# A change to a kernel

A Trainium2 kernel in raw Bass. Each change is traced through the code before it is run; then its result is given, and at the end why.

## The inputs

From the reference program:

~~~python
kernel_name = 'mk_adaln_ffn_d1_seqx_r2_ff45a4'
~~~

The reference program's inputs, by name, type and shape:

~~~text
x: float32 [32, 128, 2048]
cond_128: float32 [32, 128]
fside_S_0: float32 [128]
L0_cond_weight: float32 [128, 32, 9]
L0_cond_c_weight: float32 [128, 128]
L0_ffn_gate: float32 [8, 16]
L0_ffn_kernel: float32 [2048, 2048]
L0_ffn_bias: float32 [2048]
L0_ffn_lora_A: float32 [16, 32, 2048]
L0_ffn_lora_B: float32 [16, 2048, 32]
L0_ffn_lora_A_shared: float32 [32, 2048]
L0_ffn_lora_B_shared: float32 [2048, 32]
~~~

## The kernel

This version passes the check below. Parts that the changes do not touch are left out, as marked.

~~~python
from contextlib import ExitStack
import concourse.bass as bass
from concourse import mybir
F32 = mybir.dt.float32
F32R = mybir.dt.float32r
ALU = mybir.AluOpType
AX_X = mybir.AxisListType.X
P = 128
NS, CH, L = 32, 128, 2048
GR, TAPS = 4, 9
GC = CH // GR
S4 = 4
WIN = 16
HALF = L // 2
NCH = WIN // 2
XW = P + 2
NB, RANK, NL = 8, 32, 16
R2 = 2 * RANK
R8 = P // NL
RK = RANK // R8
NP = NS // 2
SLOTS = 11
NU = 7 * NP
NV = NS
LORA_PHASES = (1, 4, 5, 6)
AX_PHASES = (0, 1, 3, 4)
EARLY_SPLIT = {5: 0, 8: 1, 11: 2}
STAGE_AT = {2: (0,), 3: (1,), 4: (2, 3), 6: (4,), 9: (5,), 12: (6,)}
TAPS_OF = [(2, 1, 1, 0, 12, 0), (5, 0, 2, 0, 4, 12), (3, 2, 1, 0, 12, 4), (1, 0, 1, 4, 12, 0), (4, 3, 1, 0, 8, 8),
           (0, 3, 0, 8, 12, 0)]
GROUPS = (2, 0, 3, 1)
def build(nc, x, cond, conv_bias, conv_w, c_weight, gate, W, ffn_bias, lora_A, lora_B, lora_As, lora_Bs, out):
    def dram(name, shape, dt=F32):
        return nc.dram_tensor(name, shape, dt, kind="Internal").ap()
    ctx_d = dram("ctx_d", (NS, CH))
    mixed_A = dram("mixed_A", (2, P, NB, RK, NCH * R8))
    mixed_B = dram("mixed_B", (NB * R8, RK, L))
    shared_B = dram("shared_B", (RANK, L))
    part_1 = dram("part_1", (NP, P, P))
# ... lines 40 to 42 left out
    axs_d = dram("axs_d", (NP, P, 2, P))
    T4_d, T5_d, T6_d, T7_d = (dram(n, (NCH, P, HALF)) for n in ("T4", "T5", "T6", "T7"))
    A11_d, A12_d, A22_d = (dram(n, (NP, P, HALF)) for n in ("A11", "A12", "A22"))
    S1_d, S3_d, S4_d = (dram(n, (NP, P, HALF)) for n in ("S1", "S3", "S4"))
    E1_d, U2_d, U3_d, U4_d = (dram(n, (NP, P, HALF)) for n in ("E1", "U2", "U3", "U4"))
    with ExitStack() as ctx:
        def sb(name, shape, dt=F32):
            return ctx.enter_context(nc.sbuf_tensor(name, shape, dt))
        def sem(name):
            return ctx.enter_context(nc.semaphore(name))
# ... lines 53 to 80 left out
        G = sb("G", [P, NB, R8])
        acc = ctx.enter_context(nc.psum_tensor("acc", [P, 2, 2, 512], F32))
        cps = ctx.enter_context(nc.psum_tensor("cps", [P, 4, 512], F32))
        W_v = W.rearrange("(w t) (c m) -> c t w m", t=WIN, m=HALF)
        B11, B12 = W_v[0, 0:NCH], W_v[1, 0:NCH]
        B21, B22 = W_v[0, NCH:WIN], W_v[1, NCH:WIN]
        T_SRC = [B11, B21, T6_d, T7_d, T4_d, T5_d, B22]
        a_in_order = a_raw[:].rearrange("p (k c r) -> p c k r", k=RK, c=NCH)
        y_buf = [y_t[:, b] for b in range(2)]
        acc_flat = [acc[:, b].rearrange("p a n -> p (a n)") for b in range(2)]
# ... lines 91 to 95 left out
        s1_buf = g[:, 4]
        s2_buf = b_raw[:]
        ax_ps = cps[:, 3, 0:2 * P]
        ax_words = ax_hl[:].bitcast(F32)
# ... lines 100 to 116 left out
        b_turn = b_raw[:, 0:512]
        lora_B_perm = b_raw[:, 512:1024].rearrange("p (k n) -> p k n", k=RK)
        b_stage = b_raw[0:NB * R8, 512:1024]
        conv_w_in = sem("conv_w_in")
# ... lines 121 to 123 left out
        la_in = [sem("la_in0"), sem("la_in1")]
        la_used = sem("la_used")
        amix_act = sem("amix_act")
        amix_dve = sem("amix_dve")
# ... lines 128 to 162 left out
        bmix_out = sem("bmix_out")
        form_in = sem("form_in")
        form_done = sem("form_done")
        form_out = sem("form_out")
        t_in = [sem(f"t_in{k}") for k in range(4)]
        w_hi_ready = sem("w_hi_ready")
# ... lines 169 to 174 left out
        x0_lo = sem("x0_lo")
        xq_act = sem("xq_act")
        xq_dve = sem("xq_dve")
        x_hi_ready = sem("x_hi_ready")
        x_lo_ready = sem("x_lo_ready")
        cb_in = [sem("cb_in0"), sem("cb_in1")]
        conv_done = sem("conv_done")
        y_evac = sem("y_evac")
        yc_out = [sem("yc_out0"), sem("yc_out1")]
        a1_in = [sem("a1_in0"), sem("a1_in1")]
        s1_ready = sem("s1_ready")
        s2_ready = sem("s2_ready")
        s3_ready = sem("s3_ready")
        s4_ready = sem("s4_ready")
        s_out = [sem(f"s_out{i}") for i in range(3)]
        y_in = [sem("y_in0"), sem("y_in1")]
        y_hi_ready = sem("y_hi_ready")
        y_lo_ready = sem("y_lo_ready")
        a_in = sem("a_in")
        as_hi_ready = sem("as_hi_ready")
        a_hi_ready = sem("a_hi_ready")
        a_lo_ready = sem("a_lo_ready")
        ax_done = sem("ax_done")
        ax_upper = sem("ax_upper")
        ax_both = sem("ax_both")
        ax_sum = sem("ax_sum")
        ax_ready = sem("ax_ready")
        ax_hi_ready = sem("ax_hi_ready")
        ax_lo_ready = sem("ax_lo_ready")
        part_out = sem("part_out")
        axp_in = sem("axp_in")
        axs_out = [sem("axs_out0"), sem("axs_out1")]
        ax1_out = sem("ax1_out")
        ax1_in = sem("ax1_in")
        axd_ready = sem("axd_ready")
        axd_hi_ready = sem("axd_hi_ready")
        axd_lo_ready = sem("axd_lo_ready")
        axd_out = sem("axd_out")
        axs_in = [sem("axs_in0"), sem("axs_in1")]
        b_in = sem("b_in")
        bsh_in = sem("bsh_in")
        b_hi_ready = sem("b_hi_ready")
        b_lo_ready = sem("b_lo_ready")
        main_done = sem("main_done")
        lora_done = sem("lora_done")
        evac_act = sem("evac_act")
        evac_dve = sem("evac_dve")
        evac_u = sem("evac_u")
        stage_in = [sem("stage_in0"), sem("stage_in1")]
        stage_out = [sem("stage_out0"), sem("stage_out1")]
        xres_in = [sem("xres_in0"), sem("xres_in1")]
        pre_added = sem("pre_added")
        u2_in = [sem("u2_in0"), sem("u2_in1")]
        u4_out = [sem("u4_out0"), sem("u4_out1")]
        def x_split_wait(eng, v):
            if v == 0:
                eng.wait_ge(x0_lo, GR)
            else:
                eng.wait_ge(x_lo_ready, 2 * v)
        def has_conv(u):
            return u < NU and u // NP in (0, 2)
        def conv_index(u):
            return u % NP + (NP if u // NP == 2 else 0)
        def conv_sample(v):
            return 2 * (v % NP) + v // NP
        def y_index(u):
            return u - NP if u // NP == 1 else u - 2 * NP
        def lora_index(u):
            return LORA_PHASES.index(u // NP) * NP + u % NP
        def ax_index(u):
            return AX_PHASES.index(u // NP) * NP + u % NP
        def final_index(u):
            return (NP if u // NP == 4 else 0) + u % NP
        def part_index(u):
            return (NP if u // NP == 3 else 0) + u % NP
        def b_index(u):
            return lora_index(u) // 2
        def in_lora(u):
            return 0 <= u < NU and u // NP in LORA_PHASES
        def in_ax(u):
            return 0 <= u < NU and u // NP in AX_PHASES
        def early(u):
            return 0 <= u < NU and u // NP in (0, 2, 3)
        block = ctx.enter_context(nc.Block())
        @block.sync
        def _(sp):
            def load_x(v):
                if v == 1:
                    sp.wait_ge(q0_act, GR)
                    sp.wait_ge(q0_dve, GR)
                else:
                    sp.wait_ge(xq_act, v - 1)
                    sp.wait_ge(xq_dve, v - 1)
                if v == NP:
                    sp.wait_ge(bias_ready, 1)
                sp.dma_start(x_raw[:], x[conv_sample(v)]).then_inc(x_in, 16)
            def load_ctx(v):
                if v >= 2:
                    sp.wait_ge(y_evac, 4 * (v - 1))
                n = conv_sample(v)
                sp.dma_start(ctx_bias[:, v % 2, :], ctx_d[n:n + 1, :].to_broadcast([P, CH])).then_inc(cb_in[v % 2], 16)
            def load_lora_A(k):
                if k >= 2:
                    sp.wait_ge(la_used, k - 1)
                sp.dma_start(la_raw[k % 2], lora_A[:, k * R8:(k + 1) * R8, :]).then_inc(la_in[k % 2], 16)
            def load_lora_B(q):
                sp.dma_start(lora_B_raw.rearrange("p (n r) -> p n r", r=RANK),
                             lora_B.rearrange("n (q p) r -> q p n r", p=P)[q]).then_inc(lb_raw_in, 16)
            def load_t(f, c):
                k = NCH * f + c
                if k >= 4:
                    sp.wait_ge(w_lo_ready, k - 3)
                if f == 2 and c == 0:
                    sp.wait_ge(form_out, 64 * NCH)
                sp.dma_start(st[:, k % 4], T_SRC[f][c]).then_inc(t_in[k % 4], 16)
            def load_forming(j):
                if j == 0:
                    sp.wait_ge(la_used, RK)
                else:
                    sp.wait_ge(form_out, 64 * j)
                for i, quarter in enumerate((B11, B12, B21, B22)):
                    sp.dma_start(g[:, 2 + i], quarter[j]).then_inc(form_in, 16)
            def store_formed(j):
                for i, (buf, dst) in enumerate(((5, T7_d), (3, T5_d), (2, T6_d), (4, T4_d))):
                    sp.wait_ge(form_done, 4 * j + i + 1)
                    sp.dma_start(dst[j], g[:, buf]).then_inc(form_out, 16)
            def forming(u):
                if 2 <= u <= NCH + 1:
                    store_formed(u - 2)
                if 1 <= u <= NCH:
                    load_forming(u - 1)
            def load_a(u):
                f, b = u // NP, u % NP // 2
                if ax_index(u) >= 1:
                    sp.wait_ge(a_lo_ready, ax_index(u) // 2)
                sp.dma_start(a_raw[:], mixed_A[1 if f in (1, 4) else 0][:, b].rearrange("p k n -> p (k n)")
                             ).then_inc(a_in, 16)
            def load_y(u):
                f, p, b = u // NP, u % NP, u % 2
                if f == 1:
                    sp.wait_ge(yc_out[1], 16 * (p + 1))
                    if p < 2:
                        sp.wait_ge(form_out, 64 * NCH)
                elif f == 3:
                    sp.wait_ge(s_out[1], 16 * (NP if p < 2 else p + 1))
                    if p < 2:
                        sp.wait_ge(s_out[2], 16 * NP)
                elif f == 4:
                    sp.wait_ge(yc_out[1], 16 * (NP + p + 1))
                elif f == 5:
                    sp.wait_ge(s_out[0], 16 * (p + 1))
                if u - 2 >= NP and (f != 3 or p >= 2):
                    sp.wait_ge(y_lo_ready, u - 1)
                src = {1: A12_d, 3: S3_d, 4: A22_d, 5: S1_d, 6: S4_d}[f]
                sp.dma_start(y_in_buf[b], src[p]).then_inc(y_in[b], 16)
            def load_stage(u):
                f, p, b = u // NP, u % NP, u % 2
                sp.wait_ge(stage_out[b], 16 * (u // 2))
                if f == 6:
                    sp.wait_ge(u4_out[p % 2], 16 * (p // 2 + 1))
                src = {1: E1_d, 2: E1_d, 3: U2_d, 4: U3_d, 5: U3_d, 6: U4_d}[f]
                sp.dma_start(stage[b], src[p]).then_inc(stage_in[b], 16)
            def load_xres(u):
                f, p, b = u // NP, u % NP, u % 2
                n = lora_index(u)
                if n >= 2:
                    sp.wait_ge(pre_added, n - 1)
                else:
                    sp.wait_ge(form_out, 64 * NCH)
                if f == 4 and p == 0:
                    sp.wait_ge(s_out[0], 16 * NP)
                sample = 2 * p + (1 if f in (4, 5) else 0)
                cols = slice(0, HALF) if f in (1, 4) else slice(HALF, L)
                sp.dma_start(xres[b], x[sample][:, cols]).then_inc(xres_in[b], 16)
            def load_b(u):
                f, b = u // NP, u % NP // 2
                n = b_index(u)
                cols = slice(0, HALF) if f in (1, 4) else slice(HALF, L)
                if n >= 1:
                    sp.wait_ge(b_lo_ready, n)
                if f == 1 and b == 0:
                    sp.wait_ge(bmix_out, 16 * NP)
                    sp.wait_ge(bs_out, 64)
                if f == 4 and b == 0:
                    sp.wait_ge(y_lo_ready, 3 * NP)
                    sp.wait_ge(s4_ready, NP)
                for rows in (0, R2):
                    sp.dma_start(b_raw[rows:rows + RANK, :], mixed_B.rearrange("(b r) k m -> b k r m", b=NB)[b][:, :, cols]
                                 ).then_inc(b_in, 16)
                if b == 0 and f != 6:
                    for rows in (RANK, R2 + RANK):
                        sp.dma_start(b_raw[rows:rows + RANK, :], shared_B[:, cols]).then_inc(bsh_in, 16)
            def load_bias(half):
                if half == 0:
                    sp.wait_ge(xq_act, NP - 1)
                    sp.wait_ge(xq_dve, NP - 1)
                else:
                    sp.wait_ge(xq_act, NV - 1)
                    sp.wait_ge(xq_dve, NV - 1)
                row = ffn_bias.rearrange("(a m) -> a m", a=1)[:, half * HALF:(half + 1) * HALF]
                for rows in (R2, R2 + RANK):
                    sp.dma_start(x_raw[rows:rows + 1, 0:HALF], row).then_inc(bias_in, 16)
            def load_sums(u):
                p = u % NP
                for i, src in enumerate((A11_d, A12_d)):
                    if p == 0:
                        sp.wait_ge(yc_out[i], 16 * NP)
                        sp.wait_ge(y_lo_ready, 2 * NP)
                    else:
                        sp.wait_ge(s_out[1 + i], 16 * p)
                    sp.dma_start(g[:, 2 + i], src[p]).then_inc(a1_in[i], 16)
            def store_stage(u):
                f, p, b = u // NP, u % NP, u % 2
                if f == 0:
                    sp.wait_ge(evac_act, u + 1)
                else:
                    sp.wait_ge(evac_dve, u - NP + 1)
                dst = {0: E1_d[p], 1: out[2 * p][:, 0:HALF], 2: U2_d[p], 3: U3_d[p], 4: out[2 * p + 1][:, 0:HALF],
                       5: out[2 * p + 1][:, HALF:L], 6: out[2 * p][:, HALF:L]}[f]
                sp.dma_start(dst, stage[b]).then_inc(stage_out[b], 16)
            def store_mixed_A(k):
                for h in range(2):
                    sp.wait_ge(amix_act if h == 0 else amix_dve, k + 1)
                    sp.dma_start(mixed_A[h][:, :, k, :], a_stage[k % 2][:, h]).then_inc(amix_out[k % 2], 16)
            def store_part(u):
                sp.wait_ge(ax_ready, ax_index(u) + 1)
                sp.dma_start((part_1 if u // NP == 0 else part_2)[u % NP], ax[:]).then_inc(part_out, 16)
            def store_y(v):
                sp.wait_ge(y_evac, 4 * (v + 1))
                if v < NP:
                    sp.dma_start(A11_d[v], g[:, 0]).then_inc(yc_out[0], 16)
                    sp.dma_start(A12_d[v], g[:, 1]).then_inc(yc_out[1], 16)
                else:
                    sp.dma_start(A22_d[v - NP], g[:, 1]).then_inc(yc_out[1], 16)
            sp.dma_start(b_raw[:, 0:GC * TAPS], conv_w.rearrange("o i k -> o (i k)")).then_inc(conv_w_in, 16)
            sp.dma_start(cw_raw, c_weight).then_inc(small_in, 16)
            sp.dma_start(cond_raw, cond).then_inc(small_in, 16)
            sp.dma_start(bias_bc, conv_bias.rearrange("(a o) -> a o", a=1).to_broadcast([NS, CH])).then_inc(small_in, 16)
            sp.dma_start(gate_sb[:], gate).then_inc(small_in, 16)
            sp.dma_start(As_raw, lora_As).then_inc(as_raw_in, 16)
            for c in range(4):
                load_t(0, c)
            load_lora_A(0)
            sp.wait_ge(ctx_ready, 1)
            sp.dma_start(ctx_d, ctx_sum).then_inc(ctx_out, 16)
            sp.wait_ge(ctx_out, 16)
            load_ctx(0)
            load_ctx(1)
            load_x(1)
            for c in range(4, NCH):
                load_t(0, c)
            sp.wait_ge(as_done, 1)
            load_lora_A(1)
            load_lora_B(0)
            store_y(0)
            store_mixed_A(0)
            load_lora_A(2)
            load_x(2)
            load_ctx(2)
            store_mixed_A(1)
            load_lora_A(3)
            store_y(1)
            load_x(3)
            store_mixed_A(2)
            store_mixed_A(3)
            for b in range(2):
                sp.wait_ge(amix_out[b], 16 * RK)
            load_a(0)
            for u in range(1, NU):
                f, p = u // NP, u % NP
                pu, pf = u - 1, (u - 1) // NP
                if u >= 2 and pf in (0, 3):
                    store_part(pu)
                if pf == 1:
                    sp.wait_ge(ax_ready, ax_index(pu) + 1)
                    sp.dma_start(ax_first[pu % NP], ax[:]).then_inc(ax1_out, 16)
                if f == 2:
                    for i, (ready, buf, dst) in enumerate(((s1_ready, 4, S1_d), (s3_ready, 2, S3_d), (s4_ready, 3, S4_d))):
                        sp.wait_ge(ready, p + 1)
                        sp.dma_start(dst[p], g[:, buf]).then_inc(s_out[i], 16)
                for w in {3 * NP - 2: (), 3 * NP - 1: (3 * NP, 3 * NP + 1)}.get(u, (u + 2,)):
                    if w < NU and w // NP in (1, 3, 4, 5, 6):
                        load_y(w)
                if f in (2, 3):
                    load_stage(u)
                if f in LORA_PHASES:
                    load_xres(u)
                if u >= 2 and in_ax(u + 1) and (u + 1) % 2 == 0:
                    load_a(u + 1)
                if f in (1, 3, 4):
                    n = {1: 0, 3: NP, 4: 2 * NP}[f] + p
                    sp.wait_ge(part_out, 16 * ((NP if f == 4 else 0) + p + 1))
                    if n >= 1:
                        sp.wait_ge(ax_ready, NP + n)
                    sp.dma_start(ax_prev[:], (part_2 if f == 4 else part_1)[p]).then_inc(axp_in, 16)
                if f in (5, 6):
                    sp.wait_ge(lora_done, lora_index(u) - 1)
                    if f == 5:
                        sp.wait_ge(axs_out[u % 2], 16 * (NP // 2))
                    else:
                        sp.wait_ge(axd_out, 16 * NP)
                    sp.dma_start(ax_words[:, u % 2], (axs_2 if f == 5 else axs_d)[p]).then_inc(axs_in[u % 2], 16)
                if f == 5:
                    if p >= 2:
                        sp.wait_ge(u4_out[p % 2], 16 * (p // 2))
                    else:
                        sp.wait_ge(s3_ready, NP)
                        sp.wait_ge(s1_ready, NP)
                        sp.wait_ge(yc_out[1], 16 * NV)
                    sp.dma_start(u2_buf[u % 2], U2_d[p]).then_inc(u2_in[u % 2], 16)
                if f < 1:
                    sp.wait_ge(bmix_done, u)
                    load_lora_B(u)
                    sp.wait_ge(bmix_copied, u)
                    sp.dma_start(mixed_B.rearrange("p k (q m) -> q p k m", m=P)[u - 1],
                                 b_stage.rearrange("p (k m) -> p k m", k=RK)).then_inc(bmix_out, 16)
                if u == NP - 1:
                    sp.wait_ge(y_lo_ready, NP)
                    sp.wait_ge(yc_out[0], 16 * NP)
                    sp.dma_start(Bs_raw.rearrange("p (k r) -> p k r", r=RANK),
                                 lora_Bs.rearrange("(k p) r -> p k r", p=P)).then_inc(bs_raw_in, 16)
                if u == NP:
                    sp.wait_ge(bmix_copied, NP)
                    sp.dma_start(mixed_B.rearrange("p k (q m) -> q p k m", m=P)[NP - 1],
                                 b_stage.rearrange("p (k m) -> p k m", k=RK)).then_inc(bmix_out, 16)
                if f + 1 < 7:
                    for c in STAGE_AT.get(p, ()):
                        load_t(f + 1, c)
                if u + 1 in range(2 * NP, 3 * NP):
                    load_sums(u + 1)
                if early(pu):
                    store_stage(pu)
                if pf == 4:
                    sp.wait_ge(ax_lo_ready, final_index(pu) + 1)
                    sp.dma_start(axs_2[pu % NP], ax_words[:, pu % 2]).then_inc(axs_out[pu % 2], 16)
                    sp.wait_ge(axd_lo_ready, pu % NP + 1)
                    sp.dma_start(axs_d[pu % NP], axd_words).then_inc(axd_out, 16)
                if f == 4:
                    sp.wait_ge(ax1_out, 16 * NP)
                    sp.dma_start(ax_diff[:], ax_first[p]).then_inc(ax1_in, 16)
                if f in LORA_PHASES:
                    load_stage(u)
                    if p % 2 == 0:
                        load_b(u)
                if has_conv(u + 3):
                    load_x(conv_index(u + 3))
                if has_conv(u + 2):
                    load_ctx(conv_index(u + 2))
                if u in (NP - 2, 4 * NP):
                    load_bias(0 if u == NP - 2 else 1)
                if has_conv(u + 1):
                    store_y(conv_index(u + 1))
                if u == 1:
                    load_a(2)
                    store_part(0)
                if u == NP - 1:
                    sp.wait_ge(bs_copied, 1)
                    for k in range(4):
                        sp.dma_start(shared_B.rearrange("r (j k m) -> k r j m", k=4, m=P)[k],
                                     Bs_out[k * RANK:(k + 1) * RANK].rearrange("r (j m) -> r j m", m=P)).then_inc(bs_out, 16)
                forming(u)
                if pf == 5:
                    sp.wait_ge(evac_u, pu - 5 * NP + 1)
                    sp.dma_start(U4_d[pu % NP], u2_buf[pu % 2]).then_inc(u4_out[pu % 2], 16)
                if in_lora(pu):
                    store_stage(pu)
                if f + 1 < 7 and p == NP - 1:
                    load_t(f + 1, NCH - 1)
            store_stage(NU - 1)
            for b in range(2):
                sp.wait_ge(stage_out[b], 16 * (NU // 2))
                sp.wait_ge(u4_out[b], 16 * (NP // 2))
        @block.gpsimd
        def _(pool):
            V = nc.gpsimd
            V.memset(ident[:], 0.0).then_inc(id_ready, 1)
            pool.wait_ge(id_ready, 1)
            V.affine_select(out=ident[:], in_=ident[:], compare_op=ALU.not_equal, fill=1.0, base=0,
                            pattern=[[-1, P]], channel_multiplier=1).then_inc(id_ready, 1)
            for j in range(NCH):
                pool.wait_ge(form_in, 64 * (j + 1))
                V.tensor_tensor(g[:, 5], g[:, 5], g[:, 3], ALU.subtract).then_inc(form_done, 1)
                V.tensor_tensor(g[:, 3], g[:, 3], g[:, 2], ALU.subtract).then_inc(form_done, 1)
                pool.wait_ge(form_done, 4 * j + 2)
                V.tensor_tensor(g[:, 2], g[:, 5], g[:, 2], ALU.add).then_inc(form_done, 1)
                pool.wait_ge(form_done, 4 * j + 3)
                V.tensor_tensor(g[:, 4], g[:, 4], g[:, 2], ALU.subtract).then_inc(form_done, 1)
            for p in range(NP):
                pool.wait_ge(y_evac, 4 * (NP + p + 1))
                pool.wait_ge(s2_ready, p + 1)
                V.tensor_tensor(g[:, 2], g[:, 2], g[:, 0], ALU.subtract).then_inc(s3_ready, 1)
                pool.wait_ge(a1_in[1], 16 * (p + 1))
                V.tensor_tensor(g[:, 3], g[:, 3], s2_buf, ALU.subtract).then_inc(s4_ready, 1)
        @block.scalar
        def _(act):
            A = nc.scalar
            def split_t(f, c):
                k = NCH * f + c
                act.wait_ge(t_in[k % 4], 16 * (k // 4 + 1))
                if f >= 2 and c < 3:
                    act.wait_ge(main_done, NP * (f - 1))
                if f >= 1 and c >= 3:
                    act.wait_ge(w_used, 5 * (f - 1) + c - 2)
                A.copy(w_hi[:, k % SLOTS], st[:, k % 4]).then_inc(w_hi_ready, 1)
            def x_rearrange(v):
                act.wait_ge(x_in, 16 * (v + 1))
                x_split_wait(act, v - 1)
                for gr in range(2):
                    for r in range(S4):
                        ins = A.copy(x_q[r * GC:(r + 1) * GC, gr, :, 1:1 + P],
                                     x_raw[gr * GC:(gr + 1) * GC, r:L:S4].rearrange("p (w j) -> p j w", j=S4))
                ins.then_inc(xq_act, 1)
            def x_split(v):
                act.wait_ge(xq_act, v)
                act.wait_ge(xq_dve, v)
                act.wait_ge(conv_done, 4 * v)
                for i in range(2):
                    A.copy(x_hi[:, 2 * i:2 * i + 2], x_q[:, 2 * i:2 * i + 2]).then_inc(x_hi_ready, 1)
            def y_hi(u):
                f, b = u // NP, u % 2
                if u >= 2:
                    act.wait_ge(main_done, u - 1)
                    if in_ax(u - 2):
                        act.wait_ge(ax_done, ax_index(u - 2) + 1)
                if f == 0:
                    act.wait_ge(y_evac, 4 * (u + 1))
                    src = g[:, 0]
                elif f == 2:
                    act.wait_ge(s2_ready, u % NP + 1)
                    src = s2_buf
                else:
                    act.wait_ge(y_in[b], 16 * (y_index(u) // 2 + 1))
                    src = y_in_buf[b]
                A.copy(y_buf[b][:, :, 0, :], src.rearrange("p (k o) -> p k o", o=P)).then_inc(y_hi_ready, 1)
            def a_split(u):
                f, p = u // NP, u % NP
                a = ax_index(u)
                if a >= 1:
                    act.wait_ge(ax_done, a)
                if p == 0:
                    if f == 0:
                        act.wait_ge(as_copied, 1)
                    A.copy(a_parts[:, :, RANK:R2], as_sb[:, 1 if f in (1, 4) else 0]).then_inc(as_hi_ready, 1)
                act.wait_ge(a_in, 16 * (a // 2 + 1))
                A.copy(a_parts[:, :, 0:RANK].rearrange("p c (k r) -> p c k r", k=RK), a_in_order).then_inc(a_hi_ready, 1)
            def b_split(u):
                n = lora_index(u)
                act.wait_ge(b_in, 32 * (n // 2 + 1))
                act.wait_ge(bsh_in, {1: 32, 4: 64, 5: 96, 6: 96}[u // NP])
                if n >= 1:
                    act.wait_ge(lora_done, n)
                A.copy(b_hi[:], b_raw[:]).then_inc(b_hi_ready, 1)
                if u in (NP, 5 * NP):
                    act.wait_ge(bias_in, 32 if u == NP else 64)
                    if u == NP:
                        act.wait_ge(btwo_zero, 1)
                    A.copy(b_two[R2:R2 + 1, :], x_raw[R2:R2 + 1, 0:HALF])
                    A.copy(b_two[R2 + RANK:R2 + RANK + 1, :], x_raw[R2 + RANK:R2 + RANK + 1, 0:HALF]
                           ).then_inc(bias_hi_ready, 1)
            def rearrange_0(i, rows):
                gr = GROUPS[i]
                for r in rows:
                    ins = A.copy(x_q[r * GC:(r + 1) * GC, gr, :, 1:1 + P],
                                 x_raw[gr * GC:(gr + 1) * GC, r:L:S4].rearrange("p (w j) -> p j w", j=S4))
                return ins
            def split_0(i):
                act.wait_ge(q0_act, i + 1)
                act.wait_ge(q0_dve, i + 1)
                A.copy(x_hi[:, GROUPS[i]], x_q[:, GROUPS[i]]).then_inc(x0_hi, 1)
            def perm_lora_B(q):
                act.wait_ge(lb_raw_in, 16 * (q + 1))
                if q == 0:
                    act.wait_ge(ctx_out, 16)
                else:
                    act.wait_ge(bmix_out, 16 * q)
                A.copy(lora_B_perm.rearrange("p k (n r) -> p k n r", r=R8),
                       lora_B_raw.rearrange("p (n k r) -> p k n r", k=RK, r=R8)).then_inc(lb_perm, 1)
            def copy_turn(q):
                act.wait_ge(bt_done, q + 1)
                A.copy(b_turn, cps[:, 0, :]).then_inc(bt_ready, 1)
            def a_mixed_copy(k):
                act.wait_ge(la_used, k + 1)
                if k == 0:
                    act.wait_ge(ctx_done, 1)
                    act.wait_ge(cwt_done, 3)
                elif k >= 2:
                    act.wait_ge(amix_out[k % 2], 32 * (k // 2))
                src = cps[:, 3, :] if k == 1 else acc[:, 1, 0, :]
                A.copy(a_stage[k % 2][:, 0].rearrange("p b (c r) -> p b c r", c=NCH),
                       src.rearrange("p (c b r) -> p b c r", c=NCH, b=NB)).then_inc(amix_act, 1)
            def copy_ax(a):
                act.wait_ge(ax_done, a + 1)
                if a >= 1:
                    act.wait_ge(ax_ready, a)
                else:
                    act.wait_ge(ones_ready, 2)
                A.copy(ax_tmp[0:R2, :], ax_ps[R2:P, :])
                A.copy(ax_tmp[R2:P, :], ax_ps[0:R2, :]).then_inc(ax_upper, 1)
            act.dma_start(x_raw[:], x[0]).then_inc(x_in, 16)
            for d in range(3):
                act.wait_ge(cwt_done, d + 1)
                A.copy(cw_hi[:, :, 2 - d].rearrange("p g (s o) -> p s g o", s=S4),
                       cps[:, d, :].rearrange("p (s g o) -> p s g o", s=S4, g=GR)).then_inc(cw_hi_ready, 1)
            act.wait_ge(x_in, 16)
            act.wait_ge(edge_zero, 2)
            rearrange_0(0, (3,)).then_inc(q0_act, 1)
            rearrange_0(1, (2,))
            split_0(0)
# ... lines 683 to 704 left out
            for u in range(1, NU):
                f, p = u // NP, u % NP
                pu, pf = u - 1, (u - 1) // NP
                if pf == 0:
# ... lines 709 to 711 left out
                    else:
                        act.wait_ge(amix_out[pu % 2], 16 * RK)
                    A.copy(stage[pu % 2], acc_flat[pu % 2]).then_inc(evac_act, 1)
                if in_lora(pu) and pu % 2 == 0:
# ... lines 716 to 764 left out
        def _(dve):
            V = nc.vector
            def split_t(f, c):
                k = NCH * f + c
                dve.wait_ge(w_hi_ready, k + 1)
                V.tensor_tensor(w_lo[:, k % SLOTS], st[:, k % 4], w_hi[:, k % SLOTS].bitcast(F32), ALU.subtract
                                ).then_inc(w_lo_ready, 1)
            def x_rearrange(v):
                dve.wait_ge(x_in, 16 * (v + 1))
                x_split_wait(dve, v - 1)
                for gr in range(2, GR):
                    for r in range(S4):
                        ins = V.tensor_copy(x_q[r * GC:(r + 1) * GC, gr, :, 1:1 + P],
                                            x_raw[gr * GC:(gr + 1) * GC, r:L:S4].rearrange("p (w j) -> p j w", j=S4))
                ins.then_inc(xq_dve, 1)
            def x_split(v):
                for i in range(2):
                    dve.wait_ge(x_hi_ready, 2 * (v - 1) + i + 1)
                    V.tensor_tensor(x_lo[:, 2 * i:2 * i + 2], x_q[:, 2 * i:2 * i + 2],
                                    x_hi[:, 2 * i:2 * i + 2].bitcast(F32), ALU.subtract).then_inc(x_lo_ready, 1)
            def y_group(v, i):
                gr = GROUPS[i]
                dve.wait_ge(conv_done, 4 * v + i + 1)
                V.tensor_tensor(y_conv[:, :, gr * GC:(gr + 1) * GC], cps[:, gr, :].rearrange("p (t o) -> p t o", o=GC),
                                ctx_bias[:, v % 2, gr * GC:(gr + 1) * GC].unsqueeze(1).to_broadcast([P, WIN, GC]),
                                ALU.add).then_inc(y_evac, 1)
            def y_evacuate(v):
                dve.wait_ge(cb_in[v % 2], 16 * (v // 2 + 1))
                if v >= 1:
# ... lines 794 to 799 left out
                    else:
                        dve.wait_ge(s3_ready, v - NP)
                for i in range(GR):
                    y_group(v, i)
            def sums(u):
                p = u % NP
                dve.wait_ge(y_evac, 4 * (NP + p + 1))
                if p >= 1:
                    dve.wait_ge(s_out[0], 16 * p)
# ... lines 809 to 811 left out
                dve.wait_ge(s1_ready, p + 1)
                dve.wait_ge(a1_in[0], 16 * (p + 1))
                if p >= 1:
                    dve.wait_ge(s4_ready, p)
                    dve.wait_ge(y_lo_ready, u)
                else:
                    dve.wait_ge(b_lo_ready, NP // 2)
                V.tensor_tensor(s2_buf, s1_buf, g[:, 2], ALU.subtract).then_inc(s2_ready, 1)
            def y_lo(u):
                f, b = u // NP, u % 2
                src = g[:, 0] if f == 0 else s2_buf if f == 2 else y_in_buf[b]
                dve.wait_ge(y_hi_ready, u + 1)
                V.tensor_tensor(y_buf[b][:, :, 1, :], src.rearrange("p (k o) -> p k o", o=P),
                                y_buf[b][:, :, 0, :].bitcast(F32), ALU.subtract).then_inc(y_lo_ready, 1)
            def a_split(u):
                f, p = u // NP, u % NP
                if p == 0:
                    dve.wait_ge(as_hi_ready, AX_PHASES.index(f) + 1)
                    V.tensor_tensor(a_parts[:, :, R2 + RANK:2 * R2], as_sb[:, 1 if f in (1, 4) else 0],
                                    a_parts[:, :, RANK:R2].bitcast(F32), ALU.subtract)
                dve.wait_ge(a_hi_ready, ax_index(u) // 2 + 1)
                V.tensor_tensor(a_parts[:, :, R2:R2 + RANK].rearrange("p c (k r) -> p c k r", k=RK), a_in_order,
                                a_parts[:, :, 0:RANK].bitcast(F32).rearrange("p c (k r) -> p c k r", k=RK),
                                ALU.subtract).then_inc(a_lo_ready, 1)
            def b_split(u):
                dve.wait_ge(b_hi_ready, b_index(u) + 1)
                V.tensor_tensor(b_two[0:R2, :], b_raw[0:R2, :], b_hi[0:R2, :].bitcast(F32), ALU.subtract
                                ).then_inc(b_lo_ready, 1)
                if u in (NP, 5 * NP):
                    dve.wait_ge(bias_hi_ready, 1 if u == NP else 2)
                    row = slice(R2 + RANK, R2 + RANK + 1)
                    V.tensor_tensor(b_two[row, :], x_raw[row, 0:HALF], b_two[row, :].bitcast(F32), ALU.subtract
                                    ).then_inc(bias_ready, 1)
            def pre_add(u):
                b, n = u % 2, lora_index(u)
                dve.wait_ge(stage_in[b], 16 * ((u - NP) // 2 + 1))
                dve.wait_ge(xres_in[b], 16 * (n // 2 + 1))
                V.tensor_tensor(stage[b], stage[b], xres[b], ALU.add).then_inc(pre_added, 1)
            def evac(u):
                b = u % 2
                if in_lora(u):
                    dve.wait_ge(lora_done, lora_index(u) + 1)
                    dve.wait_ge(pre_added, lora_index(u) + 1)
                else:
                    dve.wait_ge(main_done, u + 1)
                    dve.wait_ge(stage_in[b], 16 * ((u - NP) // 2 + 1))
                V.tensor_tensor(stage[b], acc_flat[b], stage[b], ALU.add).then_inc(evac_dve, 1)
            def sum_ax(u):
# ... lines 860 to 874 left out
                else:
                    V.tensor_tensor(ax_tmp[:, 0:P], ax_tmp[:, 0:P], ax_tmp[:, P:2 * P], ALU.add).then_inc(ax_sum, 1)
                    dve.wait_ge(ax_sum, a - NP + 1)
                    dve.wait_ge(axp_in, 16 * (a - NP + 1))
                    V.tensor_tensor(ax[:], ax_prev[:], ax_tmp[:, 0:P], ALU.subtract if f == 3 else ALU.add
                                    ).then_inc(ax_ready, 1)
                if f == 4:
                    dve.wait_ge(ax_ready, a + 1)
                    dve.wait_ge(ax1_in, 16 * (p + 1))
                    V.tensor_tensor(ax_diff[:], ax_diff[:], ax[:], ALU.subtract).then_inc(axd_ready, 1)
            V.memset(wpad, 0.0).then_inc(wpad_zero, 1)
            V.memset(x_q[:, :, :, 0:1], 0.0).then_inc(edge_zero, 1)
# ... lines 887 to 904 left out
            for d in range(3):
                dve.wait_ge(cw_hi_ready, d + 1)
                V.tensor_tensor(cw_lo[:, :, 2 - d].rearrange("p g (s o) -> p s g o", s=S4),
                                cps[:, d, :].rearrange("p (s g o) -> p s g o", s=S4, g=GR),
                                cw_hi[:, :, 2 - d].bitcast(F32).rearrange("p g (s o) -> p s g o", s=S4), ALU.subtract
                                ).then_inc(cw_lo_ready, 1)
            dve.wait_ge(ctx_done, 1)
            V.tensor_tensor(ctx_sum, acc[0:NS, 1, 0, 0:CH], bias_bc, ALU.add).then_inc(ctx_ready, 1)
            def rearrange_0(i, rows):
                gr = GROUPS[i]
                for r in rows:
                    ins = V.tensor_copy(x_q[r * GC:(r + 1) * GC, gr, :, 1:1 + P],
                                        x_raw[gr * GC:(gr + 1) * GC, r:L:S4].rearrange("p (w j) -> p j w", j=S4))
                ins.then_inc(q0_dve, 1)
            def split_0(i):
                gr = GROUPS[i]
                dve.wait_ge(x0_hi, i + 1)
                V.tensor_tensor(x_lo[:, gr], x_q[:, gr], x_hi[:, gr].bitcast(F32), ALU.subtract).then_inc(x0_lo, 1)
            def a_mixed_copy(k):
                dve.wait_ge(la_used, k + 1)
                if k == 0:
                    dve.wait_ge(cwt_done, 3)
                elif k >= 2:
                    dve.wait_ge(amix_out[k % 2], 32 * (k // 2))
                src = cps[:, 1, :] if k == 1 else acc[:, 1, 1, :]
                V.tensor_copy(a_stage[k % 2][:, 1].rearrange("p b (c r) -> p b c r", c=NCH),
                              src.rearrange("p (c b r) -> p b c r", c=NCH, b=NB)).then_inc(amix_dve, 1)
            def copy_mixed_B(q):
                dve.wait_ge(bmix_done, q + 1)
                V.tensor_copy(b_stage, cps[0:NB * R8, 1, :]).then_inc(bmix_copied, 1)
# ... lines 935 to 975 left out
            for u in range(1, NU):
# ... lines 977 to 980 left out
                if pf in (1, 4):
                    n = final_index(pu)
                    dve.wait_ge(ax_hi_ready, n + 1)
                    V.tensor_tensor(ax_hl[R2:P, pu % 2, 0, :], ax[R2:P, :], ax_hl[R2:P, pu % 2, 0, :].bitcast(F32),
                                    ALU.subtract).then_inc(ax_lo_ready, 1)
                if pf == 4:
                    dve.wait_ge(axd_hi_ready, pu % NP + 1)
                    V.tensor_tensor(axd_hl[R2:P, 0, :], ax_diff[R2:P, :], axd_hl[R2:P, 0, :].bitcast(F32), ALU.subtract
                                    ).then_inc(axd_lo_ready, 1)
                if in_lora(pu):
# ... lines 991 to 1033 left out
        def _(pe):
            T = nc.tensor
            def conv(v):
                for i, gr in enumerate(GROUPS):
                    if v == 0:
                        pe.wait_ge(x0_lo, i + 1)
                        if i == 0:
                            pe.wait_ge(cw_lo_ready, 3)
                    elif i == 0:
                        pe.wait_ge(x_lo_ready, 2 * v)
                        pe.wait_ge(y_evac, 4 * v)
                        if v == NP:
                            pe.wait_ge(bs_copied, 1)
# ... lines 1047 to 1080 left out
            def ax_part(u):
# ... lines 1082 to 1085 left out
                if u < NP:
                    pe.wait_ge(y_evac, min(4 * max(u + 1, 2) + 3, 4 * NP))
                elif u == 2 * NP - 1:
                    pe.wait_ge(y_evac, 4 * NP + 3)
                for c in range(NCH):
                    ins = T.matmul(ax_ps, a_parts[:, c, :], y_buf[b][:, c].rearrange("p h r -> p (h r)"),
                                   start=(c == 0), stop=(c == NCH - 1))
                ins.then_inc(ax_done, 1)
            def turn_lora_B(q):
                pe.wait_ge(lb_perm, q + 1)
                pe.wait_ge(y_evac, min(4 * max(q + 2, 2), 4 * NP))
                for k4 in range(RK):
                    ins = T.transpose(cps[:, 0, k4 * P:(k4 + 1) * P], lora_B_perm[:, k4, :], ident[:])
                ins.then_inc(bt_done, 1)
            def mix_B(q):
                pe.wait_ge(bt_ready, q + 1)
                T.matmul(cps[0:NB * R8, 1, :], G[:].rearrange("p b r -> p (b r)"), b_turn, start=True, stop=True
                         ).then_inc(bmix_done, 1)
            def mix_A(k):
# ... lines 1105 to 1109 left out
                elif k == 1:
                    pe.wait_ge(y_evac, 4)
                else:
                    pe.wait_ge(amix_act, 1 if k == 2 else 3)
                    pe.wait_ge(amix_dve, 1 if k == 2 else 3)
                for t in range(WIN):
                    h = t // NCH
                    bank = cps[:, 3 - 2 * h] if k == 1 else acc[:, 1, h]
                    ins = T.matmul(bank[:, t % NCH * NB * R8:(t % NCH + 1) * NB * R8],
                                   la_raw[k % 2][:, t:L:WIN], G[:].rearrange("p b r -> p (b r)"), start=True, stop=True)
                ins.then_inc(la_used, 1)
            def product(u):
                f, p, b = u // NP, u % NP, u % 2
                pe.wait_ge(y_lo_ready, u + 1)
                if u == 1:
                    pe.wait_ge(amix_act, RK)
                    pe.wait_ge(amix_dve, RK)
                if u >= 2:
                    if u - 2 < NP:
# ... lines 1129 to 1194 left out
INPUTS = ["x", "cond_128", "fside_S_0", "L0_cond_weight", "L0_cond_c_weight", "L0_ffn_gate", "L0_ffn_kernel",
          "L0_ffn_bias", "L0_ffn_lora_A", "L0_ffn_lora_B", "L0_ffn_lora_A_shared", "L0_ffn_lora_B_shared"]
def kernel(**inputs):
# ... lines 1198 to 1202 left out
    for name in INPUTS:
        a = np.ascontiguousarray(inputs[name])
        arrays[f"in_{name}"] = a
        aps.append(nc.dram_tensor(f"in_{name}", a.shape, mybir.dt.from_np(a.dtype), kind="ExternalInput").ap())
    out = nc.dram_tensor("out", (NS, CH, L), F32, kind="ExternalOutput").ap()
# ... lines 1208 to 1211 left out
~~~

## The check

Each version is built for the chip and then run in the instruction-level simulator with its race detector on. The run must end, and the outputs must be finite and agree with the reference within bounds. A version can fail by a data race, a semaphore race, a deadlock, NaN or inf, wrong values, a read of memory that it has not written, or a refusal by the build. The simulator fills memory that was never written with NaN and refuses most reads of bytes that still belong to an earlier tile. The race detector takes semaphore waits and drains, with what follows from them, as order. Queue order serves between TensorE's matmuls and transposes, except in the row-tile case below; on another engine it does not order a compute instruction's write after an earlier compute instruction's read, whatever the distance. It also counts as data races, when nothing orders them, two engines on one PSUM bank and 32-partition quadrant, reads included; two matmuls from different row tiles of one tiling mode into one bank and quadrant; and two Pool instructions in which different Q7 cores both read or both write the same 16 partitions, the cores being counted from each operand's start partition. A wait on an engine's compute instruction covers its earlier compute instructions. Most reads of SBUF or PSUM bytes last written under another tensor's name are refused, padding included.

## Change 1, to the kernel above

~~~diff
--- before.py
+++ after.py
@@ -287,22 +287,6 @@
                 if f == 2 and c == 0:
                     sp.wait_ge(form_out, 64 * NCH)
                 sp.dma_start(st[:, k % 4], T_SRC[f][c]).then_inc(t_in[k % 4], 16)
-            def load_forming(j):
-                if j == 0:
-                    sp.wait_ge(la_used, RK)
-                else:
-                    sp.wait_ge(form_out, 64 * j)
-                for i, quarter in enumerate((B11, B12, B21, B22)):
-                    sp.dma_start(g[:, 2 + i], quarter[j]).then_inc(form_in, 16)
-            def store_formed(j):
-                for i, (buf, dst) in enumerate(((5, T7_d), (3, T5_d), (2, T6_d), (4, T4_d))):
-                    sp.wait_ge(form_done, 4 * j + i + 1)
-                    sp.dma_start(dst[j], g[:, buf]).then_inc(form_out, 16)
-            def forming(u):
-                if 2 <= u <= NCH + 1:
-                    store_formed(u - 2)
-                if 1 <= u <= NCH:
-                    load_forming(u - 1)
             def load_a(u):
                 f, b = u // NP, u % NP // 2
                 if ax_index(u) >= 1:
@@ -532,7 +516,6 @@
                     for k in range(4):
                         sp.dma_start(shared_B.rearrange("r (j k m) -> k r j m", k=4, m=P)[k],
                                      Bs_out[k * RANK:(k + 1) * RANK].rearrange("r (j m) -> r j m", m=P)).then_inc(bs_out, 16)
-                forming(u)
                 if pf == 5:
                     sp.wait_ge(evac_u, pu - 5 * NP + 1)
                     sp.dma_start(U4_d[pu % NP], u2_buf[pu % 2]).then_inc(u4_out[pu % 2], 16)
@@ -552,19 +535,24 @@
             V.affine_select(out=ident[:], in_=ident[:], compare_op=ALU.not_equal, fill=1.0, base=0,
                             pattern=[[-1, P]], channel_multiplier=1).then_inc(id_ready, 1)
             for j in range(NCH):
+                if j == 0:
+                    pool.wait_ge(la_used, RK)
+                else:
+                    pool.wait_ge(form_out, 64 * j)
+                for i, quarter in enumerate((B11, B12, B21, B22)):
+                    V.dma_start(g[:, 2 + i], quarter[j]).then_inc(form_in, 16)
                 pool.wait_ge(form_in, 64 * (j + 1))
                 V.tensor_tensor(g[:, 5], g[:, 5], g[:, 3], ALU.subtract).then_inc(form_done, 1)
                 V.tensor_tensor(g[:, 3], g[:, 3], g[:, 2], ALU.subtract).then_inc(form_done, 1)
                 pool.wait_ge(form_done, 4 * j + 2)
+                V.dma_start(T7_d[j], g[:, 5]).then_inc(form_out, 16)
                 V.tensor_tensor(g[:, 2], g[:, 5], g[:, 2], ALU.add).then_inc(form_done, 1)
+                V.dma_start(T5_d[j], g[:, 3]).then_inc(form_out, 16)
                 pool.wait_ge(form_done, 4 * j + 3)
+                V.dma_start(T6_d[j], g[:, 2]).then_inc(form_out, 16)
                 V.tensor_tensor(g[:, 4], g[:, 4], g[:, 2], ALU.subtract).then_inc(form_done, 1)
-            for p in range(NP):
-                pool.wait_ge(y_evac, 4 * (NP + p + 1))
-                pool.wait_ge(s2_ready, p + 1)
-                V.tensor_tensor(g[:, 2], g[:, 2], g[:, 0], ALU.subtract).then_inc(s3_ready, 1)
-                pool.wait_ge(a1_in[1], 16 * (p + 1))
-                V.tensor_tensor(g[:, 3], g[:, 3], s2_buf, ALU.subtract).then_inc(s4_ready, 1)
+                pool.wait_ge(form_done, 4 * j + 4)
+                V.dma_start(T4_d[j], g[:, 4]).then_inc(form_out, 16)
         @block.scalar
         def _(act):
             A = nc.scalar
~~~

### Trace

1. The diff, hunk by hunk.
   - Hunk 1 deletes `load_forming`, `store_formed` and `forming` from the sync block. They touch `g[:, 2]` to `g[:, 5]`, `form_in`, `form_done`, `form_out`, `la_used`, and DRAM `T4_d` to `T7_d`.
   - Hunk 2 deletes the call `forming(u)` from the sync loop.
   - Hunk 3, gpsimd block, forming loop: adds the waits on `la_used` and `form_out`, four loads into `g[:, 2 + i]`, and four stores to `T7_d`, `T5_d`, `T6_d`, `T4_d`.
   - Hunk 3, tail: deletes the whole `for p in range(NP)` loop. It held waits on `y_evac`, `s2_ready` and `a1_in[1]`, the writes of `g[:, 2]` and `g[:, 3]`, and the increments of `s3_ready` and `s4_ready`.

2. Constants: NS = 32, NP = 16, NCH = 8, RK = RANK // R8 = 32 // (128 // 16) = 4, NU = 112, NV = 32.

3. Forming loads. For j = 0 the new lines are `pool.wait_ge(la_used, RK)`, then four `V.dma_start(g[:, 2 + i], quarter[j]).then_inc(form_in, 16)`. `form_in` reaches 64, and the following `pool.wait_ge(form_in, 64 * (j + 1))` asks for 64. For j = 4 the entry wait is `form_out` >= 256 and the wait after the loads is 320. For j = 7 these are 448 and 512. Each value needs every increment issued so far, so no partial DMA count satisfies it. The Trainium skill's page "DMA: Bandwidth & Descriptors" says only the full count means that the data has landed, and these waits ask for exactly that.

4. Forming stores. Does a store read a slice that a later Pool instruction overwrites?
   - `T7_d[j]` reads `g[:, 5]` after `form_done` >= 4j + 2. The third instruction only reads `g[:, 5]`.
   - `T5_d[j]` reads `g[:, 3]`, written by the second instruction and covered by that same wait.
   - `T6_d[j]` reads `g[:, 2]` after 4j + 3. The fourth instruction reads `g[:, 2]` and writes `g[:, 4]`.
   - `T4_d[j]` reads `g[:, 4]` after 4j + 4.
   
   The next trip's loads overwrite all four slices, and `pool.wait_ge(form_out, 64 * j)` holds them until all four stores are complete.

5. Are the new DMAs legal on this queue? They are plain fp32 copies between SBUF and DRAM, with no transpose and no PSUM operand. The same page lists GpSimd as an issuer of direct DMAs through software descriptors.

6. Is anything lost with `load_forming`'s position on sync? It stood at u = 1, behind `sp.wait_ge(amix_out[b], 16 * RK)` and the prologue's waits. It now follows only `la_used` >= 4. Whether `g[:, 2]` to `g[:, 5]` share bytes with anything besides `la_raw` and `s1_buf` rests on alias lines that are left out (91-95, 100-116). The explicit wait kept is the one that the old code named. This remains a possible exposure and is not established.

7. Consumers of the formed data. `load_t(2, 0)` waits on `form_out` >= 64 * NCH = 512. Eight trips give 8 * 4 * 16 = 512. It is issued at f = 1, p = 2, so u = 18. The Pool loop depends on `la_used`, `form_in`, `form_out` and its own `form_done`, none of which need u = 18, so this wait can be met. `load_y` for p < 2 and `load_xres` ask for the same 512 and are met too.

8. The removed tail. In the kernel before the change, trip p carried `V.tensor_tensor(g[:, 2], g[:, 2], g[:, 0], ALU.subtract).then_inc(s3_ready, 1)` and `V.tensor_tensor(g[:, 3], g[:, 3], s2_buf, ALU.subtract).then_inc(s4_ready, 1)`. Has the diff put these somewhere else? The added lines are the two entry waits with their `if`/`else`, the load loop, the four stores and the `form_done` wait. None names `s3_ready` or `s4_ready`. The gpsimd block now ends after `V.dma_start(T4_d[j], g[:, 4])`.

9. Who waits on them still?
   - Sync, at f = 2: `(s3_ready, 2, S3_d), (s4_ready, 3, S4_d)` with `sp.wait_ge(ready, p + 1)`.
   - Vector, in `y_evacuate`: `dve.wait_ge(s3_ready, v - NP)`.
   - Vector, in `sums`: `dve.wait_ge(s4_ready, p)` for p >= 1.
   - Sync, in `load_b` at f = 4: `s4_ready` >= NP, and in its loop before the `u2_buf` load at f = 5: `s3_ready` >= NP.

10. Could a left-out line supply the increments? `sums` and `y_evacuate` are partly left out. The old Pool loop gave exactly one increment of each semaphore per p, and the waits count exactly that: p + 1 before sync stores sum p, and p before Vector's trip p. A second producer would make the value 2 after one sum, and `sp.wait_ge(ready, p + 1)` would no longer prove that sum 1 was written. The printed counts agree with Pool as sole producer, and the deleted lines are the only printed increments.

11. Running to the first block. Sync enters u = 32 (f = 2, p = 0). It first waits on `s1_ready` >= 1, produced on Vector from `y_evac` >= 4 * 17 = 68. If that passes, S1 is stored and sync reaches `sp.wait_ge(s3_ready, 1)`. The value stays 0 for the rest of the run. Sync's later work in this iteration (`load_y(34)` would be skipped as phase 2, but `load_stage(32)` is not) is never issued, so `stage_in` for u = 32 is missing.

12. Do the other engines stop as well? Vector's `evac(32)` needs `stage_in[0]` from that `load_stage(32)`. Its conv evacuation for v = 17 also names `s3_ready` >= 1. Vector therefore stops, Tensor follows through `y_evac` and the evacuation counts, and Scalar follows through `main_done`. Pool has already ended. Nobody left can raise `s3_ready`.

13. Are missing values or a race nearer than the stop? S3 and S4 are read by `load_y` for phases 3 and 6 only behind `s_out` counts that never arrive, so wrong data is not reached. The window of step 6 would come earlier, but it rests on aliases not shown and is only possible. The missing increment is met on every schedule.

14. Weighing. The moved forming traffic closes on its own counts. The loss of the `s3_ready`/`s4_ready` producer strands sync at u = 32 with a wait for 1 against a value of 0. The forecast is a deadlock, with a small chance that an unseen alias of `g` produces a data race first.

Verdict before the run: it deadlocks (chance of passing: 2 in 100).

### Result

The version deadlocked.

~~~text
DeadlockException: Deadlock detected!
simulate(): machine quiescent with 6 timeline(s) still parked — deadlock:
  Core 0: SP is stuck at I-697 (DMACopy, kernel.py:438): s3_ready (Sem175) is 0 and must be >= 1. Nothing found on this core adds to it.
  Core 0: DVE is stuck at I-5252 (EventSemaphore, just before kernel.py:776): s3_ready (Sem175) is 0 and must be >= 1. Nothing found on this core adds to it.
  Core 0: PL is stuck at I-16334 (EventSemaphore, just after kernel.py:555): barrier_Pool_Activation_PE_DVE_SP_gather (Sem96) is 0 and must be >= 4. ACT I-16325 (Drain, just after kernel.py:614) would add 1, but comes 651 instructions after I-3180, where ACT is stuck; 3 more instructions would add to it.
  Core 0: ACT is stuck at I-3180 (TensorCopy, kernel.py:596): s2_ready (Sem174) is 1 and must be >= 2. DVE I-5267 (TensorTensor, kernel.py:807) would add 1, but comes 9 instructions after I-5252, where DVE is stuck; 14 more instructions would add to it.
  Core 0: PE is stuck at I-10647 (EventSemaphore, just before kernel.py:1051): x_lo_ready (Sem164) is 34 and must be >= 36. DVE I-5269 (TensorTensor, kernel.py:771) would add 1, but comes 10 instructions after I-5252, where DVE is stuck; 27 more instructions would add to it.
~~~

## Trying a fix

Steps 8 and 11 found this fault: SP parks on s3_ready at 0 against 1, the first sum's count, and DVE parks on the same semaphore. The repair must restore Pool's sum loop after the moved forming traffic, which also brings back the s4_ready increments.

~~~diff
--- before.py
+++ after.py
@@ -554,4 +554,10 @@
                 pool.wait_ge(form_done, 4 * j + 4)
                 V.dma_start(T4_d[j], g[:, 4]).then_inc(form_out, 16)
+            for p in range(NP):
+                pool.wait_ge(y_evac, 4 * (NP + p + 1))
+                pool.wait_ge(s2_ready, p + 1)
+                V.tensor_tensor(g[:, 2], g[:, 2], g[:, 0], ALU.subtract).then_inc(s3_ready, 1)
+                pool.wait_ge(a1_in[1], 16 * (p + 1))
+                V.tensor_tensor(g[:, 3], g[:, 3], s2_buf, ALU.subtract).then_inc(s4_ready, 1)
         @block.scalar
         def _(act):
~~~

Sixteen trips again raise s3_ready and s4_ready to 16, the largest counts asked for. load_y(16) makes sync wait for form_out at 512 before load_sums reuses g[:, 2] and g[:, 3], so the moved stores are finished by then. The remaining risk is a fault after u = 32 that the deadlock hid, or an alias in left-out lines; the first run passed through the whole forming phase, which makes both unlikely. Chance of passing: 91 in 100.

The patched version passed the check.

The run confirms that restoring Pool's sum loop cures the fault, with the moved forming loads and stores all kept; it was not run on a chip. The alias risk that the forecast named stayed open on left-out lines, and the run found no race there. The patch adds no order beyond the kernel's before the change and gives up no part of the move. No other printed place needs mending.

## Why change 1 failed

The deciding rule comes from the code and the message: a wait whose increments were all removed cannot be met. Before the change, each trip of Pool's last loop raised both semaphores once, after computing the S3 and S4 sums. The restored instructions compute those sums as well as raising the counts.

A chip would be harmed too (not run). The program itself holds waits that nothing can satisfy, and the Trainium skill's page "Debugging Trainium Hangs" names unsatisfiable semaphore waits as a cause of hangs.

The trace in hindsight. The forecast was right. Steps 8 to 10 decided it, and step 11 named the stop.

Step 12 is false in two places. "Tensor follows through `y_evac` and the evacuation counts": it is parked on `x_lo_ready`. "Scalar follows through `main_done`": it is parked on `s2_ready`. Both still trace back to Vector.

Step 11 is false in one detail: at u = 32 sync does not wait on `s1_ready` first. There `pf` is 1, so `sp.wait_ge(ax_ready, ax_index(pu) + 1)` comes before it and asks for 32. The run got past that wait, and the stop at `s3_ready` stands.

Step 6 left open an alias of `g` on left-out lines. The patched version keeps the moved forming DMAs and passes, so the check finds no such race. Step 10 inferred the sole producer, since `sums` and `y_evacuate` are partly left out; the message confirms it for `s3_ready`, and it does not report on `s4_ready`.

To carry over. When a change deletes or rewrites code, list every `then_inc` in the deleted lines and check, for each wait on those semaphores, that the increments left or added can still reach its count.
